# Gated network tail: the last batch's residual load moves to a retired state buffer, and the vector engine's output normalisation moves earlier in each turn

A Trainium2 kernel in raw Bass, reviewed for correctness before it was run.

## The reference

~~~python
import numpy as np
import jax
import jax.numpy as jnp
def _softmax(x, axis=-1):
    return jax.nn.softmax(x, axis=axis)
def _gelu(x):
    return jax.nn.gelu(x, approximate=True)
def _silu(x):
    return jax.nn.silu(x)
def _sigmoid(x):
    return jax.nn.sigmoid(x)
def _layernorm(x, axis=-1, eps=1e-05):
    m = jnp.mean(x, axis=axis, keepdims=True)
    v = jnp.var(x, axis=axis, keepdims=True)
    return (x - m) / jnp.sqrt(v + eps)
def _scatter_add(tgt, idx, src, axis=0):
    return tgt.at[idx].add(src)
def _segment_sum(src, seg, n):
    return jax.ops.segment_sum(src, seg, n)
kernel_name = 'mk_adj_resnorm_d2_adj_r2_9b1f3f'
def setup_inputs(seed: int=0):
    np.random.seed(seed)
    _w = jnp.asarray
    def _rec_inputs():
        import jax
        import jax.numpy as jnp
        _gk = jax.random.key(seed)
        x = -0.000125 + 0.9999 * jax.random.normal(jax.random.fold_in(_gk, 1), (8, 1024, 256), jnp.float32)
        _a = jax.random.bernoulli(jax.random.fold_in(_gk, 2), 0.0078125, (1024, 1024))
        _af = _a.astype(jnp.float32)
        adj = _af
        return (x, adj)
    x, adj = _rec_inputs()
    def _L0_gnn_setup():
        import jax, jax.numpy as jnp
        import numpy as np
        ALPHA = 0.2
        key = jax.random.key(seed)
        k0, k1, k2, k3 = jax.random.split(key, 4)
        B, N, C, F = (64, 512, 256, 256)
        x = jax.random.normal(k0, (B, N, C), dtype=jnp.float32)
        W = jax.random.normal(k1, (C, F), dtype=jnp.float32) * (1.414 / np.sqrt(C + F))
        a = jax.random.normal(k2, (2 * F, 1), dtype=jnp.float32) * (1.414 / np.sqrt(2 * F + 1))
        beta = jnp.ones((1,), dtype=jnp.float32)
        mask = (jax.random.uniform(k3, (N, N)) < 0.3).astype(jnp.float32)
        return {'x': x, 'W': W, 'a': a, 'beta': beta, 'mask': mask}
    _L0_gnn_all = _L0_gnn_setup()
    _L0_gnn_in = {k: v for k, v in _L0_gnn_all.items() if k in ('W', 'a', 'beta')}
    del _L0_gnn_all
    def _L1_gnn_setup():
        import jax, jax.numpy as jnp
        import numpy as np
        B, N, D, T = (64, 128, 256, 3)
        def _lin(v, W, b):
            return jnp.einsum('...i,oi->...o', v, W) + b
        key = jax.random.key(seed)
        ks = jax.random.split(key, 12)
        s2 = 1.0 / np.sqrt(2 * D)
        s1 = 1.0 / np.sqrt(D)
        return {'x': jax.random.normal(ks[0], (B, N, D), jnp.float32), 'in_mat': jax.random.uniform(ks[1], (N, N), jnp.float32) / N, 'out_mat': jax.random.uniform(ks[2], (N, N), jnp.float32) / N, 'w3_w': jax.random.normal(ks[3], (D, 2 * D), jnp.float32) * s2, 'w3_b': jnp.zeros((D,), jnp.float32), 'u3_w': jax.random.normal(ks[4], (D, D), jnp.float32) * s1, 'u3_b': jnp.zeros((D,), jnp.float32), 'w4_w': jax.random.normal(ks[5], (D, 2 * D), jnp.float32) * s2, 'w4_b': jnp.zeros((D,), jnp.float32), 'w5_w': jax.random.normal(ks[6], (D, 2 * D), jnp.float32) * s2, 'w5_b': jnp.zeros((D,), jnp.float32), 'u5_w': jax.random.normal(ks[7], (D, D), jnp.float32) * s1, 'u5_b': jnp.zeros((D,), jnp.float32)}
    _L1_gnn_all = _L1_gnn_setup()
    _L1_gnn_in = {k: v for k, v in _L1_gnn_all.items() if k in ('w3_w', 'w3_b', 'u3_w', 'u3_b', 'w4_w', 'w4_b', 'w5_w', 'w5_b', 'u5_w', 'u5_b')}
    del _L1_gnn_all
    return {'x': x, 'adj': adj, 'L0_gnn_W': _L0_gnn_in['W'], 'L0_gnn_a': _L0_gnn_in['a'], 'L0_gnn_beta': _L0_gnn_in['beta'], 'L1_gnn_w3_w': _L1_gnn_in['w3_w'], 'L1_gnn_w3_b': _L1_gnn_in['w3_b'], 'L1_gnn_u3_w': _L1_gnn_in['u3_w'], 'L1_gnn_u3_b': _L1_gnn_in['u3_b'], 'L1_gnn_w4_w': _L1_gnn_in['w4_w'], 'L1_gnn_w4_b': _L1_gnn_in['w4_b'], 'L1_gnn_w5_w': _L1_gnn_in['w5_w'], 'L1_gnn_w5_b': _L1_gnn_in['w5_b'], 'L1_gnn_u5_w': _L1_gnn_in['u5_w'], 'L1_gnn_u5_b': _L1_gnn_in['u5_b']}
def reference(x, adj, L0_gnn_W, L0_gnn_a, L0_gnn_beta, L1_gnn_w3_w, L1_gnn_w3_b, L1_gnn_u3_w, L1_gnn_u3_b, L1_gnn_w4_w, L1_gnn_w4_b, L1_gnn_w5_w, L1_gnn_w5_b, L1_gnn_u5_w, L1_gnn_u5_b):
    import jax
    import jax.numpy as jnp
    def _L0_gnn_ref(x, W, a, beta, mask):
        import jax, jax.numpy as jnp
        import numpy as np
        ALPHA = 0.2
        F_ = W.shape[1]
        h = jnp.einsum('bnc,cf->bnf', x, W)
        a1, a2 = (a[:F_, 0], a[F_:, 0])
        s1 = jnp.einsum('bnf,f->bn', h, a1)
        s2 = jnp.einsum('bnf,f->bn', h, a2)
        e = jax.nn.leaky_relu(s1[:, :, None] + s2[:, None, :], negative_slope=ALPHA)
        e = e * mask[None, :, :]
        att = jax.nn.softmax(e, axis=2)
        h_prime = jnp.einsum('bij,bjf->bif', att, h)
        return jax.nn.elu(h_prime + beta * h)
    def _L1_gnn_ref(x, in_mat, out_mat, w3_w, w3_b, u3_w, u3_b, w4_w, w4_b, w5_w, w5_b, u5_w, u5_b):
        import jax, jax.numpy as jnp
        import numpy as np
        B, N, D, T = (64, 128, 256, 3)
        def _lin(v, W, b):
            return jnp.einsum('...i,oi->...o', v, W) + b
        h = x
        for _ in range(T):
            a_in = jnp.einsum('nm,bmd->bnd', in_mat, h)
            a_out = jnp.einsum('nm,bmd->bnd', out_mat, h)
            av = jnp.concatenate([a_in, a_out], axis=-1)
            z = jax.nn.sigmoid(_lin(av, w3_w, w3_b) + _lin(h, u3_w, u3_b))
            r = jax.nn.sigmoid(_lin(av, w4_w, w4_b) + _lin(h, u3_w, u3_b))
            hv = jnp.tanh(_lin(av, w5_w, w5_b) + _lin(r * h, u5_w, u5_b))
            h = (1.0 - z) * h + z * hv
        return h
    x = _layernorm(x + _L0_gnn_ref(x, L0_gnn_W, L0_gnn_a, L0_gnn_beta, adj), axis=-1)
    x = _layernorm(x + _L1_gnn_ref(x, adj, adj, L1_gnn_w3_w, L1_gnn_w3_b, L1_gnn_u3_w, L1_gnn_u3_b, L1_gnn_w4_w, L1_gnn_w4_b, L1_gnn_w5_w, L1_gnn_w5_b, L1_gnn_u5_w, L1_gnn_u5_b), axis=-1)
    return x
_drawn_inputs = setup_inputs
def setup_inputs(seed=0):
    import zlib
    import numpy as np
    out = dict(_drawn_inputs(seed))
    spreads = {'L1_gnn_w3_b': (0.0, 0.304),
     'L1_gnn_u3_b': (0.0, 0.285),
     'L1_gnn_w4_b': (0.0, 0.8),
     'L1_gnn_w5_b': (0.0, 0.1),
     'L1_gnn_u5_b': (0.0, 0.1)}
    factors = {'L0_gnn_a': 3.332}
    for name, (base, spread) in spreads.items():
        noise = np.random.default_rng([zlib.crc32(name.encode()), seed]).standard_normal(out[name].shape)
        drawn = base * np.exp(spread * noise) if base else spread * noise
        out[name] = jnp.asarray(drawn.astype(out[name].dtype))
    for name, factor in factors.items():
        out[name] = (out[name] * factor).astype(out[name].dtype)
    return out
~~~

## The kernel before

This version passed the check below.

Parts that the change does not touch are left out, as marked.

~~~python
from contextlib import ExitStack
import concourse.bass as bass
from concourse import mybir
F32 = mybir.dt.float32
F32R = mybir.dt.float32r
ALU = mybir.AluOpType
ACT = mybir.ActivationFunctionType
P = 128
BATCHES, NODES, FEAT = 8, 1024, 256
NT = NODES // P
KC = FEAT // P
HALF = 512
PER_BANK = HALF // P
HALVES = NODES // HALF
W3, U3, W43, W5, U5 = range(5)
SLOPE, EPS = 0.2, 1e-5
LOWEST = -3.0e38
STEPS = 3
GROUP = NT // 2
EXT = FEAT + 2
STORED = 3 * 16
FACTOR = {W3: 1.0, U3: 1.0, W43: 1.0, W5: 1.0, U5: 0.5}
# ... lines 23 to 28 left out
def attention_part(nc, shared, sem, own, x, adj, W, a, beta, gate_weights, biases, x1_out, x1_hi_out, x1_lo_out):
# ... lines 30 to 32 left out
    turned, turned_hi, gate_lo_ready, rest_known = shared.turned, shared.turned_hi, shared.gate_lo_ready, shared.rest_known
    x1_lo_ready, stored, state_loaded = sem("x1_lo_ready"), shared.x1_stored, shared.state_loaded
    def rows(ap):
        return ap.rearrange("p a (t f) -> p (a t) f", f=FEAT)
# ... lines 37 to 63 left out
    inv_sum = own("inv_sum", [P, 2, NT])
    stats = own("stats", [P, 2, GROUP, 6])
    moments = own("moments", [P, 2, GROUP, 2])
    var_eps = own("var_eps", [P, 2, GROUP])
    rstd = own("rstd", [P, 2, GROUP])
    bias_in = own("bias_in", [P, 5, KC])
    rest_bits = own("rest_bits", [P, NT + 1])
# ... lines 71 to 103 left out
    LAST = BATCHES - 1
    TURNED = [(t, half) for t in range(NT) for half in range(HALVES)]
    for at, gate in ((3, W3), (6, W43), (9, W5), (12, U3), (15, U5)):
        TURNED.insert(at, gate)
    QUOTAS = [2, 2, 3, 3, 3, 3, 3, 2]
    REST_USE = len(TURNED) - QUOTAS[-1]
# ... lines 110 to 114 left out
    XT, ROW = 4, 2
    USES = XT + ROW + NT
    LOS = XT + NT
# ... lines 118 to 122 left out
    def started(b, it):
        return it >= 2 or not (isinstance(b, int) and b == 0)
    def lo_count(r):
        return r + 1 if r < XT else XT if r < XT + ROW else r + 1 - ROW
    def sync(sp):
# ... lines 128 to 130 left out
        def load_x(b, wait=True):
            if wait:
                sp.wait_ge(prep_ready, USES * (b - 1) + XT)
            sp.dma_start(x_in[:, :, :], x_tiles[b]).then_inc(x_loaded, 16)
        def load_residual(b, wait=True):
            if wait:
                sp.wait_ge(sum_ready, 2 * b)
            sp.dma_start(x_res[:, :, :], x_tiles[b]).then_inc(res_loaded, 16)
        def store(b, g):
            tiles = slice(g * GROUP, (g + 1) * GROUP)
            sp.wait_ge(x1_lo_ready, 2 * b + g + 1)
            for dst, src in ((x1_out, x1[:, :, :]), (x1_hi_out, f32(x1_hi[:, :, :])), (x1_lo_out, f32(x1_lo[:, :, :]))):
                sp.dma_start(dst[b, :, tiles, :], src).then_inc(stored, 16)
        load_x(0, wait=False)
        for t in range(NT):
            sp.dma_start(adj_rows[:, t, :], adj[t * P:(t + 1) * P, :]).then_inc(adj_loaded[t], 16)
        load_x(1)
        load_residual(0, wait=False)
        for n, bias_vector in enumerate(biases):
            sp.dma_start(bias_in[:, n, :], bias_vector.rearrange("(k p) -> p k", p=P), allow_slow_non_contiguous=True).then_inc(bias_loaded, 16)
        with sp.Fori(1, BATCHES - 1) as b:
            load_x(b + 1)
            store(b - 1, 0)
            load_residual(b)
            store(b - 1, 1)
        w3, w4, w5, u3, u5 = (w.rearrange("(k p) i -> p k i", p=P) for w in gate_weights)
# ... lines 157 to 162 left out
        store(LAST - 1, 0)
        load_residual(LAST)
        sp.wait_ge(stored, STORED * 2 + 1)
        sp.wait_ge(turned, TURNED.index(W43) + 1)
        sp.dma_start(f32(shared.state_hi[:, :, :]), x1_hi_out[0]).then_inc(state_loaded, 16)
# ... lines 168 to 172 left out
    def tensor(pe):
        def prep(b, u, r):
            out = prep_bank[r % 2]
            if r >= 2 or not (isinstance(b, int) and b == 0):
                pe.wait_ge(prep_hi, USES * b + r - 1)
                lo = lo_count(r - 2) if r >= 2 else r - 1
# ... lines 179 to 259 left out
        def steps(b, u, its, following):
            for it in its:
                ahead(b, u, it, 1, following, subtract_high)
                if not following and it == NT - 1:
                    pe.wait_ge(rest_ready, 1)
                    pe.wait_ge(turned_hi, REST_USE - 1)
# ... lines 266 to 268 left out
                if following and it < USES // 2:
                    prep(b + 1, 1 - u, 2 * it)
                    prep(b + 1, 1 - u, 2 * it + 1)
                if not following:
                    for v, what in turned_in(it):
                        turn_operand(v, what)
# ... lines 275 to 291 left out
    def scalar(act):
# ... lines 293 to 343 left out
        def steps(b, u, its, following, first=False):
            for it in its:
                ahead(b, u, it, 1, following, low_probs)
                ahead(b, u, it, 4, following, score)
                ahead(b, u, it, 3, following, exponentials)
                if it == 1 and not first:
                    elu_exp(b - 1, 1)
                if it == 5:
                    elu_exp(b, 0)
                ahead(b, u, it, 2, following, high_probs)
                if following and it < USES // 2:
                    prep(b + 1, 1 - u, 2 * it)
                    prep(b + 1, 1 - u, 2 * it + 1)
                if not following:
                    for v, what in turned_in(it):
                        operand_hi(v, what)
# ... lines 360 to 387 left out
    def vector(dve):
# ... lines 389 to 406 left out
        def mask(b, u, it):
# ... lines 408 to 411 left out
            dve.wait_ge(masked, NT * b + it + 1)
            nc.vector.tensor_scalar(neg_max[:, u, it:it + 1], row_max[:, u, it:it + 1], -1.0, None,
                                    ALU.mult).then_inc(neg_max_ready, 1)
        def invert_sums(b, u, it):
# ... lines 416 to 423 left out
        def negative_part(b, g):
            dve.wait_ge(mixed_ready, NT * b + GROUP * (g + 1))
            nc.vector.tensor_scalar(elu_neg[:, :], mixed[:, g * GROUP:(g + 1) * GROUP, :].rearrange("p t f -> p (t f)"),
                                    0.0, None, ALU.min).then_inc(neg_ready, 1)
        def add_parts(b, g):
            m = mixed[:, g * GROUP:(g + 1) * GROUP, :].rearrange("p t f -> p (t f)")
            dve.wait_ge(neg_exp_ready, 2 * b + g + 1)
            nc.vector.scalar_tensor_tensor(out=m, in0=m, scalar=0.0, in1=elu_neg[:, :],
                                           op0=ALU.max, op1=ALU.add).then_inc(elu_ready, 1)
        def add_residual(b, g):
            m = mixed[:, g * GROUP:(g + 1) * GROUP, :].rearrange("p t f -> p (t f)")
            dve.wait_ge(elu_ready, 2 * b + g + 1)
# ... lines 436 to 439 left out
        def take_stats(b, g):
            dve.wait_ge(sum_ready, 2 * b + g + 1)
            for t in range(GROUP):
                last = nc.vector.bn_stats(stats[:, g, t, :], mixed[:, g * GROUP + t, :])
            last.then_inc(stats_ready, 1)
        def take_moments(b, g):
            dve.wait_ge(adj_loaded[0], 16)
            dve.wait_ge(stats_ready, 2 * b + g + 1)
            for t in range(GROUP):
                last = nc.vector.bn_aggr(moments[:, g, t, :], stats[:, g, t, :])
            last.then_inc(moments_ready, 1)
        def take_variance(b, g):
            dve.wait_ge(adj_loaded[0], 16)
            dve.wait_ge(moments_ready, 2 * b + g + 1)
            nc.vector.tensor_scalar(var_eps[:, g, :], moments[:, g, :, 1], EPS, None, ALU.add).then_inc(var_ready, 1)
        def normalise(b, g):
            dve.wait_ge(stored, STORED * (2 * b + g) + 1)
            dve.wait_ge(rstd_ready, 2 * b + g + 1)
            for t in range(GROUP):
                last = nc.vector.tensor_scalar(x1[:, t, :], mixed[:, g * GROUP + t, :],
                                               moments[:, g, t, 0:1], rstd[:, g, t:t + 1], ALU.subtract, ALU.mult)
            last.then_inc(x1_ready, 1)
        def high_part(b, g):
# ... lines 463 to 479 left out
        def bias_sums():
# ... lines 481 to 484 left out
            dve.wait_ge(bias_sum, 3)
            nc.vector.tensor_scalar(bias[:, 0:2, :], bias[:, 0:2, :], 0.5, None, ALU.mult).then_inc(bias_sum, 1)
        def beyond_high(t):
            nc.vector.tensor_reduce(rest_bits[:, t:t + 1], adj_rows[:, t, :].bitcast(mybir.dt.uint16)[:, 0::2],
# ... lines 489 to 504 left out
        BEFORE_EARLY = {1: (normalise, 0), 2: (high_part, 0), 3: (take_stats, 1), 4: (take_variance, 1)}
        BEFORE_LATE = {0: (negative_part, 1), 1: (add_parts, 1), 2: (add_residual, 1), 3: (take_moments, 1), 4: (normalise, 1),
                       5: (high_part, 1)}
        OWN_EARLY = {6: add_residual, 7: take_moments}
        OWN_LATE = {4: negative_part, 5: add_parts, 6: take_stats, 7: take_variance}
        def steps(b, u, its, following, first=False):
            for it in its:
                if not following and it:
                    for v, what in turned_in(it - 1):
                        if isinstance(what, int):
                            gate_lo(v, what)
                if following and 1 <= it <= USES // 2:
                    prep(b + 1, 1 - u, 2 * it - 2)
                    prep(b + 1, 1 - u, 2 * it - 1)
                if not first and it in BEFORE_EARLY:
                    stage, g = BEFORE_EARLY[it]
                    stage(b - 1, g)
                if it in OWN_EARLY:
                    OWN_EARLY[it](b, 0)
                if it:
                    invert_sums(b, u, it - 1)
                elif not first:
                    invert_sums(b - 1, 1 - u, NT - 1)
                ahead(b, u, it, 4, following, leaky_relu)
                if it:
                    normalise_mix(b, u, it - 1)
                elif not first:
                    normalise_mix(b - 1, 1 - u, NT - 1)
                ahead(b, u, it, 4, following, mask)
                if not first and it in BEFORE_LATE:
                    stage, g = BEFORE_LATE[it]
                    stage(b - 1, g)
                if it in OWN_LATE:
                    OWN_LATE[it](b, 0)
                if not following:
                    operands(it)
        dve.sem_inc(stored, 1)
        dve.wait_ge(weights_loaded, 48)
        n = 0
# ... lines 544 to 560 left out
        nc.vector.tensor_copy(ident_r[:, :], ident[:, :])
        nc.vector.tensor_scalar(minus_ident[:, :], ident[:, :], -1.0, None, ALU.mult).then_inc(minus_ready, 1)
        done = 0
        for it, until in enumerate((8, 9, 11, 14)):
# ... lines 565 to 581 left out
        high_part(BATCHES - 1, 0)
        for stage in (add_parts, add_residual, take_stats, take_moments, take_variance, normalise, high_part):
            stage(BATCHES - 1, 1)
    def gpsimd(pool):
        nc.gpsimd.memset(ident[:, :], 0.0).then_inc(ident_zero, 1)
        nc.gpsimd.memset(minus_half[:, :], -0.5).then_inc(ident_zero, 1)
        pool.wait_ge(ident_zero, 2)
        nc.gpsimd.affine_select(out=ident[:, :], in_=ident[:, :], compare_op=ALU.not_equal, fill=1.0, base=0,
                                pattern=[[-1, P]], channel_multiplier=1).then_inc(ident_ready, 1)
        def group(b, g):
            pool.wait_ge(var_ready, 2 * b + g + 1)
            nc.gpsimd.tensor_tensor(rstd[:, g, :], var_eps[:, g, :], minus_half[:, :], ALU.pow).then_inc(rstd_ready, 1)
            pool.wait_ge(x1_hi_ready, 2 * b + g + 1)
            nc.gpsimd.tensor_tensor(x1_lo[:, :, :], x1[:, :, :], f32(x1_hi[:, :, :]), ALU.subtract).then_inc(x1_lo_ready, 1)
        with pool.Fori(0, BATCHES) as b:
            for g in range(2):
                group(b, g)
    return sync, tensor, scalar, vector, gpsimd
def gated_part(nc, shared, sem, own, x1_in, x1_hi_in, x1_lo_in, out):
    ident, ident_r, adj_rest, bias = shared.ident, shared.ident_r, shared.adj_rest, shared.bias
    adjT_hi, gates_hi, gates_lo, adj_rows = shared.adjT_hi, shared.gates_hi, shared.gates_lo, shared.adj_rows
    h_hi, h_lo, lower, upper = shared.state_hi, shared.state_lo, shared.lower, shared.upper
    reset = own("reset", [P, KC, HALF])
    cand = own("cand", [P, KC, HALF])
    adjT_lo = own("adjT_lo", [P, NT, NODES], F32R)
    reset_hi = own("reset_hi", [P, KC, HALF], F32R)
    reset_lo = own("reset_lo", [P, KC, HALF], F32R)
    aT_hi = own("aT_hi", [P, KC, NODES], F32R)
    aT_lo = own("aT_lo", [P, KC, NODES], F32R)
    hT_hi = [own(f"hT_hi{s}", [P, KC, NODES], F32R) for s in range(2)]
    hT_lo = [own(f"hT_lo{s}", [P, KC, NODES], F32R) for s in range(2)]
    stats = own("out_stats", [P, NT, 6])
    moments = own("out_moments", [P, NT, 2])
    var_eps = own("out_var_eps", [P, NT])
    rstd = own("out_rstd", [P, NT])
    minus_half = own("out_minus_half", [P, NT])
    hT = [adj_rows[:, 2 * s:2 * s + 2, :] for s in range(2)]
    z_tanh = adj_rows[:, 4:6, :]
    result = adj_rows[:, 6:8, :].rearrange("p a (t f) -> p (a t) f", f=FEAT)
    x1_stored, state_loaded, residual_loaded, stored = shared.x1_stored, shared.state_loaded, sem("residual_loaded"), sem("out_stored")
    adj_done, aT_hi_ready, aT_lo_ready = sem("adj_done"), sem("aT_hi_ready"), sem("aT_lo_ready")
    first_turned, hT_copied = sem("first_turned"), sem("hT_copied")
    hT_hi_ready = [sem(f"hT_hi_ready{s}") for s in range(2)]
    hT_lo_ready = [sem(f"hT_lo_ready{s}") for s in range(2)]
    z_done, z_ready, r_done, r_ready = sem("z_done"), sem("z_ready"), sem("r_done"), sem("r_ready")
    reset_ready, reset_hi_ready, reset_lo_ready = sem("reset_ready"), sem("reset_hi_ready"), sem("reset_lo_ready")
    cand_done, cand_ready = sem("cand_done"), sem("cand_ready")
    diff_ready, scaled_ready, hT_ready = sem("diff_ready"), sem("scaled_ready"), sem("hT_ready")
    turned_back, h_hi_ready, h_lo_ready = sem("turned_back"), sem("h_hi_ready"), sem("h_lo_ready")
    y_ready, y_stats, y_moments, y_var, y_rstd, y_normal = (
        sem("y_ready"), sem("y_stats"), sem("y_moments"), sem("y_var"), sem("y_rstd"), sem("y_normal"))
    power_ready, adj_turned, adjT_lo_ready = sem("power_ready"), sem("adj_turned"), sem("adjT_lo_ready")
    PAIRS, TURNS = BATCHES // 2, 2 * STEPS
    out_tiles = out.rearrange("b (t p) f -> b p t f", p=P)
    PIECES = [(c, o) for c in range(HALVES) for o in range(KC)]
    ADJ_TILES = [(t, half_) for t in range(NT) for half_ in range(HALVES)]
    def half(c):
        return slice(c * HALF, (c + 1) * HALF)
    def chunk(k):
        return slice(k * P, (k + 1) * P)
    def sync(sp):
        def load_state(pair, s, wait=True):
            if wait:
                sp.wait_ge(adj_done, 4 * (TURNS * pair + s))
            b = 2 * pair + s
            sp.dma_start(f32(h_hi[:, :, :]), x1_hi_in[b]).then_inc(state_loaded, 16)
            sp.dma_start(f32(h_lo[:, :, :]), x1_lo_in[b]).then_inc(state_loaded, 16)
        def load_residual(b, wait=True):
            if wait:
                sp.wait_ge(stored, 16 * b)
            sp.dma_start(result[:, :, :], x1_in[b]).then_inc(residual_loaded, 16)
        def store(b):
            sp.wait_ge(y_normal, b + 1)
            sp.dma_start(out_tiles[b], result[:, :, :]).then_inc(stored, 16)
        sp.wait_ge(x1_stored, STORED * 2 * BATCHES + 1)
        sp.wait_ge(adj_done, 1)
        load_residual(0, wait=False)
        load_state(0, 1)
        with sp.Fori(0, PAIRS - 1) as pair:
            load_state(pair + 1, 0)
            store(2 * pair)
            load_residual(2 * pair + 1)
            load_state(pair + 1, 1)
            store(2 * pair + 1)
            load_residual(2 * pair + 2)
        store(BATCHES - 2)
        load_residual(BATCHES - 1)
        for q in range(4):
            tiles = slice(2 * q, 2 * q + 2)
            sp.wait_ge(y_normal, BATCHES + q)
            sp.dma_start(out_tiles[BATCHES - 1][:, tiles, :], result[:, tiles, :]).then_inc(stored, 16)
        sp.wait_ge(stored, 16 * (BATCHES + 3))
    def gpsimd(pool):
        nc.gpsimd.memset(minus_half[:, :], -0.5).then_inc(power_ready, 1)
        pool.wait_ge(power_ready, 1)
        with pool.Fori(0, BATCHES - 1) as b:
            pool.wait_ge(y_var, b + 1)
            nc.gpsimd.tensor_tensor(rstd[:, :], var_eps[:, :], minus_half[:, :], ALU.pow).then_inc(y_rstd, 1)
        for q in range(4):
            tiles = slice(2 * q, 2 * q + 2)
            pool.wait_ge(y_var, BATCHES + q)
            nc.gpsimd.tensor_tensor(rstd[:, tiles], var_eps[:, tiles], minus_half[:, tiles], ALU.pow).then_inc(y_rstd, 1)
    def tensor(pe):
        def network(with_rest):
            def neighbours(n, pair, step, c):
                for f in range(KC):
                    q = 2 * c + f
                    if not (isinstance(n, int) and n == 0):
                        pe.wait_ge(cand_ready, 4 * n - 4 + q + 1)
                    prods = [prod for m in range(NT) for prod in (
                        (h_hi[:, m, chunk(f)], adjT_hi[:, m, half(c)]),
                        (h_lo[:, m, chunk(f)], adjT_hi[:, m, half(c)]),
                        (h_hi[:, m, chunk(f)], adjT_lo[:, m, half(c)]))[:3 if with_rest else 2]]
                    for i, (w, m) in enumerate(prods):
                        last = nc.tensor.matmul(lower[q][:, :], w, m, start=(i == 0), stop=(i == len(prods) - 1))
                    last.then_inc(adj_done, 1)
            def turn_first(n, pair, s):
                for q, (c, k) in enumerate(PIECES):
                    if not (isinstance(n, int) and n == 0):
                        pe.wait_ge(r_ready, 4 * n - 4 + q + 1)
                    for t in range(PER_BANK):
                        dst = upper[q][:, t * P:(t + 1) * P]
                        nc.tensor.matmul(dst, h_hi[:, c * PER_BANK + t, chunk(k)], ident_r[:, :], start=(t == 0), stop=False,
                                         skip_group_check=True)
                        last = nc.tensor.matmul(dst, h_lo[:, c * PER_BANK + t, chunk(k)], ident_r[:, :], start=False, stop=True,
                                                skip_group_check=True)
                    last.then_inc(first_turned, 1)
            def turn_back(n, s, q):
                for t in range(2):
                    for k in range(KC):
                        col = (2 * q + t) * P
                        last = nc.tensor.transpose(lower[q][:, t * FEAT + k * P:t * FEAT + (k + 1) * P],
                                                   hT[s][:, k, col:col + P], ident[:, :])
                last.then_inc(turned_back, 1)
            def gate(bank_, prods, start, stop):
                for i, (w, m) in enumerate(prods):
# ... lines 718 to 723 left out
            def update(n, pair, step, s, c):
                for o in range(KC):
                    q = 2 * c + o
                    if not (isinstance(n, int) and n == 0) and step:
                        pe.wait_ge(r_ready, 4 * n - 4 + q + 1)
                    pe.wait_ge(hT_lo_ready[s], 4 * (STEPS * pair + step) + 4)
# ... lines 730 to 732 left out
            def reset_gate(n, c):
                for o in range(KC):
                    q = 2 * c + o
                    pe.wait_ge(z_ready, 4 * n + q + 1)
                    gate(upper[q][:, :], weights(W43, o, aT_hi, aT_lo, half(c)), False, True).then_inc(r_done, 1)
            def candidate_neighbours(n, back, c):
                for o in range(KC):
                    q = 2 * c + o
                    if back is not None:
                        pe.wait_ge(back[0], back[1] + q + 1)
                    gate(lower[q][:, :], weights(W5, o, aT_hi, aT_lo, half(c)), True, False)
            def candidate_reset(n, c):
# ... lines 745 to 747 left out
            def turn(pair, j, first=False):
                n = TURNS * pair + j
                step, s = divmod(j, 2)
                if step == 0:
# ... lines 752 to 760 left out
                neighbours(n, pair, step, 1)
                back = None
                if not first:
                    pe.wait_ge(hT_ready, 4 * n)
                    back = (y_ready, 8 * pair - 4 if j == 0 else 8 * pair) if j in (0, TURNS - 1) else (h_lo_ready, 16 * pair + 4 * (j - 1))
                def back_half(c):
                    if not first:
                        pe.wait_ge(aT_lo_ready, 4 * n + 2 * c + 2)
                        for q in (2 * c, 2 * c + 1):
# ... lines 770 to 774 left out
                reset_gate(n, 0)
                candidate_neighbours(n, back, 0)
                reset_gate(n, 1)
                candidate_reset(n, 0)
                candidate_neighbours(n, back, 1)
                candidate_reset(n, 1)
            turn(0, 0, first=True)
            with pe.Fori(0, PAIRS - 1) as pair:
                for j in range(1, TURNS):
                    turn(pair, j)
                turn(pair + 1, 0)
            for j in range(1, TURNS):
                turn(PAIRS - 1, j)
            for q in range(4):
                pe.wait_ge(cand_ready, 4 * (TURNS * PAIRS - 1) + q + 1)
                pe.wait_ge(hT_ready, 4 * (TURNS * PAIRS - 1) + 2 * (q // 2) + 2)
                turn_back(TURNS * PAIRS, 1, q)
        def turn_adjacency():
            for v, (t, half_) in enumerate(ADJ_TILES):
# ... lines 794 to 809 left out
    def scalar(act):
# ... lines 811 to 815 left out
        def first_state(pair, s):
            for q, (c, k) in enumerate(PIECES):
                act.wait_ge(first_turned, 8 * pair + 4 * s + q + 1)
                nc.scalar.activation(hT[s][:, k, half(c)], upper[q][:, :], ACT.Copy).then_inc(hT_copied, 1)
                nc.scalar.activation(hT_hi[s][:, k, half(c)], upper[q][:, :], ACT.Copy).then_inc(hT_hi_ready[s], 1)
        def state_hi(pair, j):
            n = TURNS * pair + j
            for q in range(4):
                act.wait_ge(turned_back, 4 * n - 4 + q + 1)
                nc.scalar.activation(h_hi[:, 2 * q:2 * q + 2, :], lower[q][:, :].rearrange("p (t f) -> p t f", t=2),
                                     ACT.Copy).then_inc(h_hi_ready, 1)
# ... lines 827 to 854 left out
        def new_state_hi(n, s, c):
            for o in range(KC):
                act.wait_ge(hT_ready, 4 * n + 2 * c + o + 1)
                nc.scalar.activation(hT_hi[s][:, o, half(c)], hT[s][:, o, half(c)], ACT.Copy).then_inc(hT_hi_ready[s], 1)
        def turn(pair, j, first=False):
            n = TURNS * pair + j
            step, s = divmod(j, 2)
            neighbours_hi(n, 0)
            if step == 0:
                first_state(pair, s)
            neighbours_hi(n, 1)
            if j not in (0, TURNS - 1):
                state_hi(pair, j)
            update(n, 0)
# ... lines 869 to 879 left out
        turn(0, 0)
        with act.Fori(0, PAIRS - 1) as pair:
            for j in range(1, TURNS):
                turn(pair, j)
            turn(pair + 1, 0)
        for j in range(1, TURNS):
            turn(PAIRS - 1, j)
    def vector(dve):
        def neighbours_lo(n, c):
# ... lines 889 to 896 left out
                nc.vector.tensor_tensor(hT_lo[s][:, k, half(c)], upper[q][:, :], f32(hT_hi[s][:, k, half(c)]),
                                        ALU.subtract).then_inc(hT_lo_ready[s], 1)
        def state_lo(pair, j):
            for q in range(4):
                dve.wait_ge(h_hi_ready, 16 * pair + 4 * (j - 1) + q + 1)
                nc.vector.tensor_tensor(h_lo[:, 2 * q:2 * q + 2, :], lower[q][:, :].rearrange("p (t f) -> p t f", t=2),
                                        f32(h_hi[:, 2 * q:2 * q + 2, :]), ALU.subtract).then_inc(h_lo_ready, 1)
        def reset_gate(n, s, c):
            for o in range(KC):
                q = 2 * c + o
                dve.wait_ge(r_ready, 4 * n + q + 1)
                nc.vector.scalar_tensor_tensor(out=reset[:, o, :], in0=reset[:, o, :], scalar=1.0, in1=hT[s][:, o, half(c)],
                                               op0=ALU.add, op1=ALU.mult).then_inc(reset_ready, 1)
            for o in range(KC):
                q = 2 * c + o
                dve.wait_ge(reset_hi_ready, 4 * n + q + 1)
                nc.vector.tensor_tensor(reset_lo[:, o, :], reset[:, o, :], f32(reset_hi[:, o, :]),
                                        ALU.subtract).then_inc(reset_lo_ready, 1)
        def new_state(n, s, c):
            for o in range(KC):
                q = 2 * c + o
                piece = hT[s][:, o, half(c)]
                dve.wait_ge(cand_ready, 4 * n + q + 1)
                nc.vector.tensor_tensor(cand[:, o, :], cand[:, o, :], piece, ALU.subtract).then_inc(diff_ready, 1)
                dve.wait_ge(diff_ready, 4 * n + q + 1)
                nc.vector.scalar_tensor_tensor(out=cand[:, o, :], in0=z_tanh[:, o, half(c)], scalar=1.0, in1=cand[:, o, :],
                                               op0=ALU.add, op1=ALU.mult).then_inc(scaled_ready, 1)
                dve.wait_ge(scaled_ready, 4 * n + q + 1)
                nc.vector.scalar_tensor_tensor(out=piece, in0=cand[:, o, :], scalar=0.5, in1=piece,
                                               op0=ALU.mult, op1=ALU.add).then_inc(hT_ready, 1)
        def new_state_lo(pair, step, s, c):
            for o in range(KC):
                dve.wait_ge(hT_hi_ready[s], 4 * (STEPS * pair + step + 1) + 2 * c + o + 1)
                nc.vector.tensor_tensor(hT_lo[s][:, o, half(c)], hT[s][:, o, half(c)], f32(hT_hi[s][:, o, half(c)]),
                                        ALU.subtract).then_inc(hT_lo_ready[s], 1)
        def add_residual(b, back):
            dve.wait_ge(residual_loaded, 16 * b + 16)
            for q in range(4):
                tiles = slice(2 * q, 2 * q + 2)
                dve.wait_ge(turned_back, back + q + 1)
                nc.vector.tensor_tensor(result[:, tiles, :], lower[q][:, :].rearrange("p (t f) -> p t f", t=2),
                                        result[:, tiles, :], ALU.add).then_inc(y_ready, 1)
        def result_norm(b):
            for q in range(4):
                dve.wait_ge(y_ready, 4 * b + q + 1)
                for t in range(2):
                    last = nc.vector.bn_stats(stats[:, 2 * q + t, :], result[:, 2 * q + t, :])
                last.then_inc(y_stats, 1)
            dve.wait_ge(power_ready, 1)
            dve.wait_ge(y_stats, 4 * b + 4)
            for t in range(NT):
                last = nc.vector.bn_aggr(moments[:, t, :], stats[:, t, :])
            last.then_inc(y_moments, 1)
            dve.wait_ge(y_moments, b + 1)
            nc.vector.tensor_scalar(var_eps[:, :], moments[:, :, 1], EPS, None, ALU.add).then_inc(y_var, 1)
        def result_scale(b):
            dve.wait_ge(y_rstd, b + 1)
            for t in range(NT):
                last = nc.vector.tensor_scalar(result[:, t, :], result[:, t, :], moments[:, t, 0:1], rstd[:, t:t + 1],
                                               ALU.subtract, ALU.mult)
            last.then_inc(y_normal, 1)
        def turn(pair, j, first=False):
            n = TURNS * pair + j
            step, s = divmod(j, 2)
            b = None if first else 2 * pair - 1 if j == 0 else 2 * pair if j == TURNS - 1 else None
            neighbours_lo(n, 0)
            if step == 0:
                first_state_lo(pair, s)
            neighbours_lo(n, 1)
            if b is not None:
                add_residual(b, 4 * n - 4)
            elif not first:
                state_lo(pair, j)
            reset_gate(n, s, 0)
            if b is not None:
                result_norm(b)
            reset_gate(n, s, 1)
            new_state(n, s, 0)
            if step < STEPS - 1:
                new_state_lo(pair, step, s, 0)
            new_state(n, s, 1)
            if step < STEPS - 1:
                new_state_lo(pair, step, s, 1)
            if b is not None:
                result_scale(b)
        dve.wait_ge(shared.rest_known, 1)
        rest = dve.value_load(adj_rest[0:1, 0:1].bitcast(mybir.dt.int32))
        with dve.If(rest != 0):
            dve.wait_ge(x1_stored, STORED * 2 * BATCHES + 1)
            for v, (t, half_) in enumerate(ADJ_TILES):
                blocks, cols = slice(half_ * PER_BANK, (half_ + 1) * PER_BANK), slice(t * P, (t + 1) * P)
                dve.wait_ge(adj_turned, v + 1)
                nc.vector.tensor_tensor(adjT_lo[:, blocks, cols], lower[v % 4][:, :].rearrange("p (k n) -> p k n", k=PER_BANK),
                                        f32(adjT_hi[:, blocks, cols]), ALU.subtract).then_inc(adjT_lo_ready, 1)
        turn(0, 0, first=True)
        with dve.Fori(0, PAIRS - 1) as pair:
            for j in range(1, TURNS):
                turn(pair, j)
            turn(pair + 1, 0)
        for j in range(1, TURNS):
            turn(PAIRS - 1, j)
        add_residual(BATCHES - 1, 4 * (TURNS * PAIRS) - 4)
        for q in range(4):
            dve.wait_ge(y_ready, 4 * (BATCHES - 1) + q + 1)
            for t in (2 * q, 2 * q + 1):
                last = nc.vector.bn_stats(stats[:, t, :], result[:, t, :])
            last.then_inc(y_stats, 1)
            dve.wait_ge(y_stats, 4 * (BATCHES - 1) + q + 1)
            for t in (2 * q, 2 * q + 1):
                last = nc.vector.bn_aggr(moments[:, t, :], stats[:, t, :])
            last.then_inc(y_moments, 1)
            dve.wait_ge(y_moments, BATCHES + q)
            nc.vector.tensor_scalar(var_eps[:, 2 * q:2 * q + 2], moments[:, 2 * q:2 * q + 2, 1], EPS, None, ALU.add).then_inc(y_var, 1)
        for q in range(4):
            dve.wait_ge(y_rstd, BATCHES + q)
            for t in (2 * q, 2 * q + 1):
                last = nc.vector.tensor_scalar(result[:, t, :], result[:, t, :], moments[:, t, 0:1], rstd[:, t:t + 1],
                                               ALU.subtract, ALU.mult)
            last.then_inc(y_normal, 1)
    return sync, tensor, scalar, vector, gpsimd
def graph_network(nc, x, adj, W, a, beta, w3_w, w3_b, u3_w, u3_b, w4_w, w4_b, w5_w, w5_b, u5_w, u5_b, out):
    shape = [BATCHES, P, NT, FEAT]
    x1 = [nc.dram_tensor(name, shape, F32, kind="Internal").ap() for name in ("x1_rows", "x1_hi_rows", "x1_lo_rows")]
    with ExitStack() as ctx:
        def sb(name, shape, dt=F32):
            return ctx.enter_context(nc.sbuf_tensor(name, shape, dt))
        def sem(name):
            return ctx.enter_context(nc.semaphore(name))
        shared = Shared()
        shared.ident, shared.ident_r = sb("identity", [P, P]), sb("identity_r", [P, P], F32R)
        shared.adj_rows, shared.adjT_hi = sb("adj_rows", [P, NT, NODES]), sb("adjT_hi", [P, NT, NODES], F32R)
        shared.adj_rest = sb("adj_rest", [1, 1])
        shared.gates_hi = [sb(f"gate{g}_hi", [P, KC, FEAT], F32R) for g in range(5)]
        shared.gates_lo = [sb(f"gate{g}_lo", [P, KC, FEAT], F32R) for g in range(5)]
        shared.bias = sb("bias", [P, 3, KC])
        shared.lower = [ctx.enter_context(nc.psum_tensor(f"lower{k}", [P, HALF], F32)) for k in range(4)]
        shared.upper = [ctx.enter_context(nc.psum_tensor(f"upper{k}", [P, HALF], F32)) for k in range(4)]
        shared.mixed_ready, shared.turned, shared.turned_hi = sem("mixed_ready"), sem("turned"), sem("turned_hi")
        shared.gate_lo_ready, shared.rest_known = sem("gate_lo_ready"), sem("rest_known")
        shared.x1_stored, shared.state_loaded = sem("x1_stored"), sem("state_loaded")
        shared.uses = 5 + HALVES * NT
        with ExitStack() as first:
            def own(name, shape, dt=F32):
                return first.enter_context(nc.sbuf_tensor(name, shape, dt))
            attention = attention_part(nc, shared, sem, own, x, adj, W, a, beta, (w3_w, w4_w, w5_w, u3_w, u5_w),
                                       (w3_b, u3_b, w4_b, w5_b, u5_b), *x1)
        shared.state_hi, shared.state_lo = sb("state_hi", [P, NT, FEAT], F32R), sb("state_lo", [P, NT, FEAT], F32R)
        gated = gated_part(nc, shared, sem, sb, *x1, out)
        block = ctx.enter_context(nc.Block())
        @block.sync
        def _(sp):
            attention[0](sp)
# ... lines 1049 to 1065 left out
_INS = ['x', 'adj', 'L0_gnn_W', 'L0_gnn_a', 'L0_gnn_beta', 'L1_gnn_w3_w', 'L1_gnn_w3_b', 'L1_gnn_u3_w', 'L1_gnn_u3_b',
        'L1_gnn_w4_w', 'L1_gnn_w4_b', 'L1_gnn_w5_w', 'L1_gnn_w5_b', 'L1_gnn_u5_w', 'L1_gnn_u5_b']
_OUTS = [((8, 1024, 256), 'float32')]
def kernel(**inputs):
# ... lines 1070 to 1075 left out
    for name in _INS:
        a = _np.ascontiguousarray(inputs[name])
        arrays[f"in_{name}_dram"] = a
        args.append(nc.dram_tensor(f"in_{name}_dram", a.shape, _mybir.dt.from_np(a.dtype), kind="ExternalInput").ap())
    for i, (shape, dtype) in enumerate(_OUTS):
        dt = _mybir.dt.from_np(_np.dtype(dtype))
        args.append(nc.dram_tensor(f"out_{i}_dram", shape, dt, kind="ExternalOutput").ap())
# ... lines 1083 to 1087 left out
~~~

## The change

The last batch's residual no longer queues behind the store of the batch before it. It is loaded into `last_result`, a view of `hT[0]`, as soon as the tensor engine has turned that state back for the last time, and the final add, normalisation and stores work in that view. Inside a turn the vector engine now runs `result_norm` directly after `add_residual` and `result_scale` between the two reset gates, so each finished batch is stored sooner and the kernel's tail is shorter.

~~~diff
--- before.py
+++ after.py
@@ -617,8 +617,9 @@
     minus_half = own("out_minus_half", [P, NT])
     hT = [adj_rows[:, 2 * s:2 * s + 2, :] for s in range(2)]
     z_tanh = adj_rows[:, 4:6, :]
     result = adj_rows[:, 6:8, :].rearrange("p a (t f) -> p (a t) f", f=FEAT)
+    last_result = hT[0].rearrange("p a (t f) -> p (a t) f", f=FEAT)
     x1_stored, state_loaded, residual_loaded, stored = shared.x1_stored, shared.state_loaded, sem("residual_loaded"), sem("out_stored")
     adj_done, aT_hi_ready, aT_lo_ready = sem("adj_done"), sem("aT_hi_ready"), sem("aT_lo_ready")
     first_turned, hT_copied = sem("first_turned"), sem("hT_copied")
     hT_hi_ready = [sem(f"hT_hi_ready{s}") for s in range(2)]
@@ -663,14 +664,15 @@
             load_residual(2 * pair + 1)
             load_state(pair + 1, 1)
             store(2 * pair + 1)
             load_residual(2 * pair + 2)
+        sp.wait_ge(turned_back, 4 * (TURNS * PAIRS - 1))
+        sp.dma_start(last_result, x1_in[BATCHES - 1]).then_inc(residual_loaded, 16)
         store(BATCHES - 2)
-        load_residual(BATCHES - 1)
         for q in range(4):
             tiles = slice(2 * q, 2 * q + 2)
             sp.wait_ge(y_normal, BATCHES + q)
-            sp.dma_start(out_tiles[BATCHES - 1][:, tiles, :], result[:, tiles, :]).then_inc(stored, 16)
+            sp.dma_start(out_tiles[BATCHES - 1][:, tiles, :], last_result[:, tiles, :]).then_inc(stored, 16)
         sp.wait_ge(stored, 16 * (BATCHES + 3))
     def gpsimd(pool):
         nc.gpsimd.memset(minus_half[:, :], -0.5).then_inc(power_ready, 1)
         pool.wait_ge(power_ready, 1)
@@ -928,9 +930,9 @@
             for o in range(KC):
                 dve.wait_ge(hT_hi_ready[s], 4 * (STEPS * pair + step + 1) + 2 * c + o + 1)
                 nc.vector.tensor_tensor(hT_lo[s][:, o, half(c)], hT[s][:, o, half(c)], f32(hT_hi[s][:, o, half(c)]),
                                         ALU.subtract).then_inc(hT_lo_ready[s], 1)
-        def add_residual(b, back):
+        def add_residual(b, back, result=result):
             dve.wait_ge(residual_loaded, 16 * b + 16)
             for q in range(4):
                 tiles = slice(2 * q, 2 * q + 2)
                 dve.wait_ge(turned_back, back + q + 1)
@@ -966,20 +968,20 @@
             if b is not None:
                 add_residual(b, 4 * n - 4)
             elif not first:
                 state_lo(pair, j)
+            if b is not None:
+                result_norm(b)
             reset_gate(n, s, 0)
             if b is not None:
-                result_norm(b)
+                result_scale(b)
             reset_gate(n, s, 1)
             new_state(n, s, 0)
             if step < STEPS - 1:
                 new_state_lo(pair, step, s, 0)
             new_state(n, s, 1)
             if step < STEPS - 1:
                 new_state_lo(pair, step, s, 1)
-            if b is not None:
-                result_scale(b)
         dve.wait_ge(shared.rest_known, 1)
         rest = dve.value_load(adj_rest[0:1, 0:1].bitcast(mybir.dt.int32))
         with dve.If(rest != 0):
             dve.wait_ge(x1_stored, STORED * 2 * BATCHES + 1)
@@ -994,13 +996,13 @@
                 turn(pair, j)
             turn(pair + 1, 0)
         for j in range(1, TURNS):
             turn(PAIRS - 1, j)
-        add_residual(BATCHES - 1, 4 * (TURNS * PAIRS) - 4)
+        add_residual(BATCHES - 1, 4 * (TURNS * PAIRS) - 4, last_result)
         for q in range(4):
             dve.wait_ge(y_ready, 4 * (BATCHES - 1) + q + 1)
             for t in (2 * q, 2 * q + 1):
-                last = nc.vector.bn_stats(stats[:, t, :], result[:, t, :])
+                last = nc.vector.bn_stats(stats[:, t, :], last_result[:, t, :])
             last.then_inc(y_stats, 1)
             dve.wait_ge(y_stats, 4 * (BATCHES - 1) + q + 1)
             for t in (2 * q, 2 * q + 1):
                 last = nc.vector.bn_aggr(moments[:, t, :], stats[:, t, :])
@@ -1009,9 +1011,9 @@
             nc.vector.tensor_scalar(var_eps[:, 2 * q:2 * q + 2], moments[:, 2 * q:2 * q + 2, 1], EPS, None, ALU.add).then_inc(y_var, 1)
         for q in range(4):
             dve.wait_ge(y_rstd, BATCHES + q)
             for t in (2 * q, 2 * q + 1):
-                last = nc.vector.tensor_scalar(result[:, t, :], result[:, t, :], moments[:, t, 0:1], rstd[:, t:t + 1],
+                last = nc.vector.tensor_scalar(last_result[:, t, :], last_result[:, t, :], moments[:, t, 0:1], rstd[:, t:t + 1],
                                                ALU.subtract, ALU.mult)
             last.then_inc(y_normal, 1)
     return sync, tensor, scalar, vector, gpsimd
 def graph_network(nc, x, adj, W, a, beta, w3_w, w3_b, u3_w, u3_b, w4_w, w4_b, w5_w, w5_b, u5_w, u5_b, out):
~~~

## The check

The check is the build for the chip, then a run in the instruction-level simulator with its race detector on. The run must end, and the outputs must be finite and agree with the reference within bounds. The ways it can end:

A. it passes
B. a data race: two accesses to the same memory (SBUF, PSUM or DRAM) that nothing orders, a PSUM bank conflict among them
C. a semaphore race: a wait that different increments can meet, or an increment or clear that is not ordered with a wait and can change what the wait sees
D. deadlock or hang: instructions wait on each other for ever, whether the build finds the cycle, the simulator stops, or the run times out
E. NaN or inf turns up in an output or on the way
F. wrong values: finite, but they differ from the reference by more than the check allows
G. a read of memory that was never written or still holds another tile's data, or an access out of bounds
H. the build refuses the kernel: no space, an operand or instruction that the hardware rules do not allow, or a check of the builder such as low-precision accumulation
I. the chip stops the program with an error

## The review, before the run

**Reuse of `hT[0]`.** There are 24 turns (n = 0..23), and every turn but the first adds 4 to `turned_back`. The value 92, which is `4 * (TURNS * PAIRS - 1)`, is reached after turn 23 has transposed `hT[0]`. Those transposes wait for `hT_ready >= 92`, so the vector engine's writes of turn 22 are complete. ScalarE's last reads of `hT[0]`, in `new_state_hi`, precede them through `hT_hi_ready`. Turn 23 and the closing `turn_back` use `hT[1]`. The DMA into `last_result` is therefore ordered after every older access.

**Shape.** `[P, 2, 1024]` viewed as `[P, 8, 256]` matches `x1_in[7]`. The default `result=result` binds the outer view, and the last call passes `last_result`.

**`result`.** Nothing writes it after batch 6, so `store(6)` can overlap the tail safely.

**`stored`.** Seven whole stores and four quarter stores give 176, which equals `16 * (BATCHES + 3)`. Only this total is waited for at the end, so overlap among those stores does no harm.

**Moved normalisation.** `result_norm` needs `y_ready` from the vector engine itself. `result_scale` needs `y_rstd`, and GpSimd gives that after `y_var` alone. No cycle arises. `y_ready` is still raised before the reset gates, so PE's `back` wait is unaffected.

**`stats`, `moments`, `var_eps`, `rstd` for batch 7.** `result_norm(6)` waited for `y_moments`, and `result_scale(6)` waited for `y_rstd`. The tail's writes come after the vector engine's own waits for `diff_ready` and `scaled_ready` in turn 23, which follow `result_scale(6)`, and GpSimd follows `y_var`. These are safe.

**Deadlock.** Reaching `turned_back` 92 needs `aT_lo_ready`, `hT_ready` and gate progress, none of which needs `store(6)`.

**`residual_loaded`, the place that deserves the least trust.** Each earlier load was chained to the one before it. `load_residual(b)` waits for `stored >= 16 * b`, which needs `y_normal`, which follows the vector engine's wait for the previous residual. At most one load was ever adding to the semaphore.

The new load drops that chain. Loads 0 to 5 bring the semaphore to 96. Load 6 is issued at the end of the loop and should take it to 112. The sync engine then waits only for `turned_back >= 92` and issues load 7 on the same semaphore.

The vector engine consumes load 6 in turn 23, in `add_residual(6, ...)`, with `dve.wait_ge(residual_loaded, 16 * b + 16)`, that is 112. In its program this follows `neighbours_lo(23, 1)`. PE's turn-back needs only `aT_lo_ready` 96 from that point, so `turned_back` can reach 92 before the vector engine has seen 112. No path leads from the completion of load 6 to the issue of load 7.

Both DMAs may thus be in flight, and 96 + 16 can be made of increments from either. The Trainium skill's page "DMA: Bandwidth & Descriptors" says that DMAs on one queue do not complete in order. It warns that two DMAs in flight on one semaphore can pass a wait before the first has landed.

In ordinary timing load 6 is issued about five turns earlier and has long landed, so the values would come out right. A detector that judges by ordering should still object. The rest of the kernel avoids this form: `adj_loaded[t]` has one semaphore per tile, and the other shared DMA semaphores shown are waited on as totals or chained.

A separate semaphore for the last load would close this, or a wait before it for `y_ready` of batch 6 (at least 25), which follows the vector engine's 112 wait.

**Numerics.** The arithmetic is unchanged.

The main doubt is whether the detector treats DMAs of one issuing engine as ordered, in which case the kernel passes.

A 0.28, B 0.06, C 0.60, D 0.02, E 0.01, F 0.01, G 0.01, H 0.01, I 0.00

Forecast: C

## The result

The version failed with a semaphore race.

~~~text
SemaphoreRace: SP (I-225) increments semaphore 160:residual_loaded from 112 to 128 and is not ordered after DVE (I-12885)'s wait for it >= 112, which can be met by SP (I-221) (incremented it to 112) and also by this update: on hardware the wait may pass after either.
~~~

## The repair

A later version passed the same check. Against the failing version:

~~~diff
--- before.py
+++ after.py
@@ -625,19 +625,19 @@
     hT_hi_ready = [sem(f"hT_hi_ready{s}") for s in range(2)]
     hT_lo_ready = [sem(f"hT_lo_ready{s}") for s in range(2)]
     z_done, z_ready, r_done, r_ready = sem("z_done"), sem("z_ready"), sem("r_done"), sem("r_ready")
     reset_ready, reset_hi_ready, reset_lo_ready = sem("reset_ready"), sem("reset_hi_ready"), sem("reset_lo_ready")
     cand_done, cand_ready = sem("cand_done"), sem("cand_ready")
     diff_ready, scaled_ready, hT_ready = sem("diff_ready"), sem("scaled_ready"), sem("hT_ready")
     turned_back, h_hi_ready, h_lo_ready = sem("turned_back"), sem("h_hi_ready"), sem("h_lo_ready")
     y_ready, y_stats, y_moments, y_var, y_rstd, y_normal = (
         sem("y_ready"), sem("y_stats"), sem("y_moments"), sem("y_var"), sem("y_rstd"), sem("y_normal"))
-    power_ready, adj_turned, adjT_lo_ready = sem("power_ready"), sem("adj_turned"), sem("adjT_lo_ready")
+    last_loaded, power_ready, adj_turned, adjT_lo_ready = sem("last_loaded"), sem("power_ready"), sem("adj_turned"), sem("adjT_lo_ready")
     PAIRS, TURNS = BATCHES // 2, 2 * STEPS
     out_tiles = out.rearrange("b (t p) f -> b p t f", p=P)
     PIECES = [(c, o) for c in range(HALVES) for o in range(KC)]
     ADJ_TILES = [(t, half_) for t in range(NT) for half_ in range(HALVES)]
     def half(c):
         return slice(c * HALF, (c + 1) * HALF)
     def chunk(k):
         return slice(k * P, (k + 1) * P)
     def sync(sp):
@@ -660,19 +660,19 @@
         load_state(0, 1)
         with sp.Fori(0, PAIRS - 1) as pair:
             load_state(pair + 1, 0)
             store(2 * pair)
             load_residual(2 * pair + 1)
             load_state(pair + 1, 1)
             store(2 * pair + 1)
             load_residual(2 * pair + 2)
         sp.wait_ge(turned_back, 4 * (TURNS * PAIRS - 1))
-        sp.dma_start(last_result, x1_in[BATCHES - 1]).then_inc(residual_loaded, 16)
+        sp.dma_start(last_result, x1_in[BATCHES - 1]).then_inc(last_loaded, 16)
         store(BATCHES - 2)
         for q in range(4):
             tiles = slice(2 * q, 2 * q + 2)
             sp.wait_ge(y_normal, BATCHES + q)
             sp.dma_start(out_tiles[BATCHES - 1][:, tiles, :], last_result[:, tiles, :]).then_inc(stored, 16)
         sp.wait_ge(stored, 16 * (BATCHES + 3))
     def gpsimd(pool):
         nc.gpsimd.memset(minus_half[:, :], -0.5).then_inc(power_ready, 1)
         pool.wait_ge(power_ready, 1)
@@ -925,20 +925,19 @@
                                                op0=ALU.add, op1=ALU.mult).then_inc(scaled_ready, 1)
                 dve.wait_ge(scaled_ready, 4 * n + q + 1)
                 nc.vector.scalar_tensor_tensor(out=piece, in0=cand[:, o, :], scalar=0.5, in1=piece,
                                                op0=ALU.mult, op1=ALU.add).then_inc(hT_ready, 1)
         def new_state_lo(pair, step, s, c):
             for o in range(KC):
                 dve.wait_ge(hT_hi_ready[s], 4 * (STEPS * pair + step + 1) + 2 * c + o + 1)
                 nc.vector.tensor_tensor(hT_lo[s][:, o, half(c)], hT[s][:, o, half(c)], f32(hT_hi[s][:, o, half(c)]),
                                         ALU.subtract).then_inc(hT_lo_ready[s], 1)
-        def add_residual(b, back, result=result):
-            dve.wait_ge(residual_loaded, 16 * b + 16)
+        def add_residual(back, result):
             for q in range(4):
                 tiles = slice(2 * q, 2 * q + 2)
                 dve.wait_ge(turned_back, back + q + 1)
                 nc.vector.tensor_tensor(result[:, tiles, :], lower[q][:, :].rearrange("p (t f) -> p t f", t=2),
                                         result[:, tiles, :], ALU.add).then_inc(y_ready, 1)
         def result_norm(b):
             for q in range(4):
                 dve.wait_ge(y_ready, 4 * b + q + 1)
                 for t in range(2):
@@ -960,19 +959,20 @@
         def turn(pair, j, first=False):
             n = TURNS * pair + j
             step, s = divmod(j, 2)
             b = None if first else 2 * pair - 1 if j == 0 else 2 * pair if j == TURNS - 1 else None
             neighbours_lo(n, 0)
             if step == 0:
                 first_state_lo(pair, s)
             neighbours_lo(n, 1)
             if b is not None:
-                add_residual(b, 4 * n - 4)
+                dve.wait_ge(residual_loaded, 16 * b + 16)
+                add_residual(4 * n - 4, result)
             elif not first:
                 state_lo(pair, j)
             if b is not None:
                 result_norm(b)
             reset_gate(n, s, 0)
             if b is not None:
                 result_scale(b)
             reset_gate(n, s, 1)
             new_state(n, s, 0)
@@ -991,19 +991,20 @@
                 nc.vector.tensor_tensor(adjT_lo[:, blocks, cols], lower[v % 4][:, :].rearrange("p (k n) -> p k n", k=PER_BANK),
                                         f32(adjT_hi[:, blocks, cols]), ALU.subtract).then_inc(adjT_lo_ready, 1)
         turn(0, 0, first=True)
         with dve.Fori(0, PAIRS - 1) as pair:
             for j in range(1, TURNS):
                 turn(pair, j)
             turn(pair + 1, 0)
         for j in range(1, TURNS):
             turn(PAIRS - 1, j)
-        add_residual(BATCHES - 1, 4 * (TURNS * PAIRS) - 4, last_result)
+        dve.wait_ge(last_loaded, 16)
+        add_residual(4 * (TURNS * PAIRS) - 4, last_result)
         for q in range(4):
             dve.wait_ge(y_ready, 4 * (BATCHES - 1) + q + 1)
             for t in (2 * q, 2 * q + 1):
                 last = nc.vector.bn_stats(stats[:, t, :], last_result[:, t, :])
             last.then_inc(y_stats, 1)
             dve.wait_ge(y_stats, 4 * (BATCHES - 1) + q + 1)
             for t in (2 * q, 2 * q + 1):
                 last = nc.vector.bn_aggr(moments[:, t, :], stats[:, t, :])
             last.then_inc(y_moments, 1)
~~~

## Which parts matter

Each of these was run through the same check:

- only the part of the repair at lines 634 to 634 (from `power_ready, adj_turned, adjT_lo_ready = sem("power_ready"), sem("adj_`) of the failing version: failed with a semaphore race, as before
- the repair without its part at lines 669 to 669 (from `sp.dma_start(last_result, x1_in[BATCHES - 1]).then_inc(residual_loaded`) of the failing version: failed with a semaphore race, as before

## Why

The fault is the new load in the sync engine's tail:

`sp.wait_ge(turned_back, 4 * (TURNS * PAIRS - 1))`
`sp.dma_start(last_result, x1_in[BATCHES - 1]).then_inc(residual_loaded, 16)`

Each residual load adds 16 to `residual_loaded`, and the vector engine consumes load b with `dve.wait_ge(residual_loaded, 16 * b + 16)`. Loads 0 to 5 bring the count to 96. Load 6, issued by `load_residual(2 * pair + 2)` in the loop's last trip (pair 2), brings it to 112. The new load, batch 7, brings it to 128. These are the two updates in the message, "incremented it to 112" and "from 112 to 128".

The wait for 112 belongs to batch 6. It stands in `turn(PAIRS - 1, 5)`, which is n = 23, after `neighbours_lo(n, 1)`.

Before the change, `load_residual(7)` waited for `stored >= 112`. That needed `store(6)`, which waited for `y_normal >= 7`, and the vector engine raises that only after its wait for 112. The chain therefore put load 7 behind the wait for load 6. The change issues the load ahead of `store(BATCHES - 2)` and guards it with `turned_back >= 92` only.

That count does not stand in for the lost chain. The nearest visible waits before PE's turn-back of turn 23 are on `hT_ready` and `aT_lo_ready`, and PE's waits on `y_ready` come later, in `candidate_neighbours`. `turned_back` can thus reach 92 while the vector engine has not yet passed 112. Increments from both loads can then meet the wait, and the tool says so.

The repair gives the last load its own semaphore. The line that removes the fault is `sp.dma_start(last_result, x1_in[BATCHES - 1]).then_inc(last_loaded, 16)`. With it, `residual_loaded` receives only loads 0 to 6, all still chained through `stored`, and `last_loaded` has one producer and one wait.

The runs of parts agree. Declaring the semaphore alone failed as before, and the repair without the changed `then_inc` failed as before.

The remaining edits follow from it. `dve.wait_ge(last_loaded, 16)` orders the tail's read of `last_result` after its load. The wait for `residual_loaded` moves out of `add_residual` because the tail's old wait for 128 would no longer be met. Neither of these edits was removed on its own, so their necessity is read from the code (not run).

This is a cure. Each wait on these two semaphores can now be met only once the load whose data it protects has landed, and the early load into `hT[0]` is kept.

The reuse of `hT[0]`, the earlier `result_norm` and `result_scale`, and the closing stores from `last_result` are not the fault. They stand unchanged in the version that passed.

Another repair would hold the load back until `y_ready >= 25`, which follows the wait for 112. It could give up some of the early start (not run). The text of the part runs' messages is not printed beyond "as before".

## On a chip

It could do harm: the Trainium skill's page "DMA: Bandwidth & Descriptors" says that the engines of one DMA finish independently, and that with two DMAs in flight on one semaphore a wait can pass on the later one's increments while the earlier data has not fully landed, so batch 6 could be added to a stale residual. By the code, load 6 can be issued once batch 5 is stored, which happens around turn 18, and load 7 comes in turn 23, so harm would need a very late first load. No run on a chip is shown.

## The review in hindsight

The review named the fault, the line and the right letter. The step that decided it was to ask what had kept only one load in flight, and then to see that the new load "drops that chain". It worked out 96 and 112, and it checked whether `turned_back >= 92` implied the vector engine's wait for 112; the tool's message names that same wait. Its first remedy, a separate semaphore, is the one the passing version uses. Its second, the wait for `y_ready`, was not run.

It kept 0.28 for a pass, on the thought that the detector might treat DMAs of one issuing engine as ordered; the page it cited speaks of the chip and not of the detector, so that doubt was open. One small flaw remains: it said that the other shared DMA semaphores shown are "waited on as totals or chained", while the waits on `state_loaded` are in lines left out above. That claim played no part in the result.

## What to carry to other kernels

When a DMA is issued earlier than before, find the wait that used to precede it and list everything that wait ordered, the counting of its semaphore included. Where the previous load on the same semaphore went into another buffer, a guard that makes the destination buffer free does not by itself show that this load has been consumed. Where each load is waited for by its own count and not as part of a total, and neither the completion of load k nor every wait for it is ordered before the issue of load k+1, order one of them there or give the later load its own semaphore, and then change both its increment and its wait.
